# A change to a kernel

A Trainium2 kernel in raw Bass. Each change is traced through the code before it is run; then its result is given, and at the end why.

## The inputs

From the reference program:

~~~python
kernel_name = 'mk_decoder_postln_d1_seqx_r2_2adac8'
~~~

The reference program's inputs, by name, type and shape:

~~~text
x: float32 [16, 224, 512]
ctx_1024: float32 [16, 750, 512]
L0_attn_ln_gamma: float32 [512]
L0_attn_ln_beta: float32 [512]
L0_attn_w_qkv: float32 [512, 3072]
L0_attn_w_out: float32 [1024, 512]
L0_attn_log_temp: float32 [1]
L0_xattn_Wq: float32 [512, 512]
L0_xattn_bq: float32 [512]
L0_xattn_Wk: float32 [512, 512]
L0_xattn_bk: float32 [512]
L0_xattn_Wv: float32 [512, 512]
L0_xattn_bv: float32 [512]
L0_xattn_We: float32 [512, 512]
L0_xattn_be: float32 [512]
L0_ffn_ln1_weight: float32 [512]
L0_ffn_ln1_bias: float32 [512]
L0_ffn_ln2_weight: float32 [512]
L0_ffn_ln2_bias: float32 [512]
L0_ffn_qkv_weight: float32 [768, 512]
L0_ffn_proj_weight: float32 [512, 512]
L0_ffn_router_weight: float32 [512, 8]
L0_ffn_moe_w1: float32 [8, 512, 1024]
L0_ffn_moe_w2: float32 [8, 1024, 512]
~~~

## The kernel

This version passes the check below. Parts that the changes do not touch are left out, as marked.

~~~python
import math
from contextlib import ExitStack, contextmanager
import concourse.bass as bass
from concourse import mybir
F32 = mybir.dt.float32
BF16 = mybir.dt.bfloat16
I32 = mybir.dt.int32
U32 = mybir.dt.uint32
I16 = mybir.dt.int16
I8 = mybir.dt.int8
ALU = mybir.AluOpType
ACT = mybir.ActivationFunctionType
AX = mybir.AxisListType
RMAX = bass.bass_isa.ReduceOp.max
# ... lines 15 to 17 left out
P = 128
NB, NS, D = 16, 224, 512
T = NB * NS
TT = T // P
KC = D // P
H1, DH1 = 16, 64
IN1 = H1 * DH1
# ... lines 25 to 30 left out
LG = 4
FLOOR = -0.5 + 2.0 ** -17
# ... lines 33 to 35 left out
def phase(nc, prefix, *names):
# ... lines 37 to 41 left out
            def _(pool):
                for s in sems:
                    pool.sem_clear(s)
class Chain:
    def __init__(self, eng, sem, base=0):
        self.eng, self.sem, self.base, self.n = eng, sem, base, 0
    def link(self, ins):
        ins.then_inc(self.sem, 1)
        self.n += 1
        self.eng.wait_ge(self.sem, self.base + self.n)
def pot_scale(nc, ch, m, s, inv, t):
    v = nc.vector
    ch.link(v.tensor_scalar(t[:, 0:1], m, 1e-8, None, ALU.max))
    ch.link(v.tensor_scalar(t[:, 1:2].bitcast(I32), t[:, 0:1].bitcast(I32), 0x7F800000, None, ALU.bitwise_and))
    ch.link(v.tensor_scalar(t[:, 2:3], t[:, 1:2], 127.0 / 64.0, t[:, 0:1], ALU.mult, ALU.is_lt))
    ch.link(v.tensor_scalar(t[:, 3:4], t[:, 1:2], 1.0 / 64.0, None, ALU.mult))
    ch.link(v.tensor_scalar(s, t[:, 2:3], 1.0, t[:, 3:4], ALU.add, ALU.mult))
    ch.link(v.reciprocal(inv, s))
def decoder_kernel(nc, a, out):
    V, S, G, PE = nc.vector, nc.scalar, nc.gpsimd, nc.tensor
    ctx = ExitStack()
    with ctx:
# ... lines 64 to 69 left out
        def sb(name, shape, dt=F32, st=ctx, side="low"):
# ... lines 71 to 92 left out
        fence_sem = ctx.enter_context(nc.semaphore("fence"))
        def fence(eng):
            eng.sem_inc(fence_sem)
        x_d = a["x"].rearrange("b n d -> (b n) d")
# ... lines 97 to 101 left out
        identb = own("identb", [P, P], BF16)
        ones = own("ones", [P, P])
        E, FF = 8, 1024
        CAP = math.ceil(T * 2 / E * 1.25)
        SLOTS = E * CAP
        xs_d = scratch("rows_by_slot", (SLOTS, D))
        sc = own("scales", [P, 64])
        t8 = own("scale_steps", [P, 8])
        part = own("part_max", [P, 64])
# ... lines 111 to 113 left out
        psum = ps("psum", [P, 8, D])
        names = {}
        def col(name):
            i = names.setdefault(name, len(names))
            return sc[:, i:i + 1]
        with phase(nc, "const", "zero", "id", "ch") as (zero, idn, ch), nc.Block() as block:
            @block.gpsimd
            def _(pool):
                G.memset(ident[:, :], 0.0).then_inc(zero, 1)
                G.memset(ones[:, :], 1.0)
                pool.wait_ge(zero, 1)
                G.affine_select(out=ident[:, :], in_=ident[:, :], compare_op=ALU.not_equal, fill=1.0, base=0,
                                pattern=[[-1, P]], channel_multiplier=1).then_inc(idn, 1)
            @block.vector
            def _(dve):
                dve.wait_ge(idn, 1)
                V.tensor_copy(identb[:, :], ident[:, :])
                V.memset(sc[:, :], 0.0).then_inc(ch, 1)
                V.memset(part[:, :], 0.0)
                dve.wait_ge(ch, 1)
                V.memset(col("eps"), EPS)
        def scale_of(name, partials):
            with phase(nc, "sc" + name, "red", "all", "ch") as (red_done, all_done, chs), nc.Block() as block:
                @block.vector
                def _(dve):
                    V.tensor_reduce(red[:, 0:1], partials, axis=AX.X, op=ALU.max).then_inc(red_done, 1)
                    dve.wait_ge(all_done, 1)
                    pot_scale(nc, Chain(dve, chs), red[:, 1:2], col("s_" + name), col("i_" + name), t8)
                @block.gpsimd
                def _(pool):
                    pool.wait_ge(red_done, 1)
                    G.partition_all_reduce(red[:, 1:2], red[:, 0:1], P, RMAX).then_inc(all_done, 1)
        def absolute_scale(name, partials, unit):
            with phase(nc, "ab" + name, "red", "all", "ch") as (red_done, all_done, chs), nc.Block() as block:
                @block.vector
                def _(dve):
                    V.tensor_reduce(red[:, 0:1], partials, axis=AX.X, op=ALU.max).then_inc(red_done, 1)
# ... lines 151 to 158 left out
                def _(pool):
                    pool.wait_ge(red_done, 1)
                    G.partition_all_reduce(red[:, 1:2], red[:, 0:1], P, RMAX).then_inc(all_done, 1)
# ... lines 162 to 164 left out
                def _(dve):
                    ch = Chain(dve, chs)
                    ch.link(V.tensor_copy(col(name), factors[0]))
                    for f in factors[1:]:
                        ch.link(V.tensor_scalar(col(name), col(name), f, None, ALU.mult))
        def statistics(eng, rows, stat, sts, chs, var_done, std_done):
# ... lines 171 to 182 left out
        def inverse_deviations(dve, stat, chs, var_done, std_done):
            V.tensor_copy(stat[:, :, 0], stat[:, :, 7]).then_inc(var_done, 1)
            dve.wait_ge(std_done, 1)
# ... lines 186 to 188 left out
            ch.link(V.tensor_scalar(stat[:, :, 4], stat[:, :, 7], col("eps"), -0.5, ALU.add, ALU.mult))
# ... lines 190 to 192 left out
        def deviations(act, stat, var_done, std_done):
            act.wait_ge(var_done, 1)
            S.activation(stat[:, :, 1], stat[:, :, 0], ACT.Sqrt, bias=col("eps"), scale=1.0).then_inc(std_done, 1)
        def ln_stats(prefix, rows, stat):
            with phase(nc, prefix, "st", "ch", "var", "std") as (sts, chs, var_done, std_done), nc.Block() as block:
                @block.vector
                def _(dve):
                    statistics(dve, rows, stat, sts, chs, var_done, std_done)
                @block.scalar
                def _(act):
                    deviations(act, stat, var_done, std_done)
        def normalised(prefix, rows, stat, then=None, measured=False):
            per = 1 if then is None else 1 + then.steps
            with phase(nc, prefix, "st", "ch", "var", "std") as (sts, chs, var_done, std_done), nc.Block() as block:
                @block.vector
                def _(dve):
                    if not measured:
                        statistics(dve, rows, stat, sts, chs, var_done, std_done)
                    with dve.Fori(0, TT // LG) as i:
                        ch = Chain(dve, chs, i * per + (0 if measured else 6))
                        tiles = [rows[:, bass.ts(i * LG + q, 1), :].rearrange("p a d -> p (a d)") for q in range(LG)]
                        for q, tile in enumerate(tiles):
                            at = stat[:, bass.ts(i * LG + q, 1), :].rearrange("p a d -> p (a d)")
                            done = V.tensor_scalar(tile, tile, at[:, 6:7], at[:, 2:3], ALU.subtract, ALU.mult)
                        ch.link(done)
                        if then is not None:
                            then(dve, ch, i, tiles)
                        assert ch.n == per
                @block.scalar
                def _(act):
                    if not measured:
                        deviations(act, stat, var_done, std_done)
        L1 = ExitStack()
        open_arena("arena_1", SBUF, L1)
# ... lines 227 to 283 stand in the diff
                    ch.link(V.tensor_copy(n, ni))
                    ch.link(V.scalar_tensor_tensor(r, n, -0.693359375, x, ALU.mult, ALU.add))
                    ch.link(V.scalar_tensor_tensor(r, n, 2.12194440e-4, r, ALU.mult, ALU.add))
                    ch.link(V.tensor_scalar(p, r, 1.0 / 5040, 1.0 / 720, ALU.mult, ALU.add))
                    for c in (1.0 / 120, 1.0 / 24, 1.0 / 6, 0.5, 1.0, 1.0):
                        ch.link(V.tensor_scalar(p, p, r, c, ALU.mult, ALU.add))
                    ch.link(V.tensor_scalar(t8[:, 1:2], n, 127.0, 8388608.0, ALU.add, ALU.mult))
                    ch.link(V.tensor_copy(t8[:, 2:3].bitcast(I32), t8[:, 1:2]))
                    ch.link(V.tensor_scalar(p, p, t8[:, 2:3], 4096.0, ALU.mult, ALU.mult))
                    ch.link(V.tensor_copy(ni, p))
                    ch.link(V.tensor_copy(t8[:, 3:4], ni))
# ... lines 295 to 377 stand in the diff
            NPAIR = H1 // 2
            PIECES = ((0, 2), (2, 4), (4, 6), (6, NBLK))
            UN = 2 * len(PIECES)
            lv = sb("qk_levels", [P, 2, 2, D], I16, st)
            dmx = sb("dots_max_by_pair_and_batch", [P, NPAIR * NB], F32, st)
            def piece(m):
                p, i = divmod(m, UN)
                return p + (NPAIR if i >= len(PIECES) else 0), PIECES[i % len(PIECES)]
            def in_order(products_of, dots_of):
                for m in range(UN):
                    products_of(m)
                for p in range(NPAIR):
                    for i in range(UN):
                        if p + 1 < NPAIR:
                            products_of((p + 1) * UN + i)
                        for b in range(i * NB // UN, (i + 1) * NB // UN):
                            dots_of(p, b)
            with phase(nc, "qd", "mm", "lv", "mv", "dm", "mt", "cl") as (mm_done, lv_ready, moved, d_mm, max_taken, cleared), nc.Block() as block:
                @block.tensor
                def _(pe):
                    def products_of(m):
                        oc, (lo, hi) = piece(m)
                        if m >= 2:
                            pe.wait_ge(lv_ready, m - 1)
                        for k in range(KC):
                            for j in range(lo, hi):
                                last = PE.matmul(psum[:, 2 * (m % 2) + j - lo, :], qkvw_q[:, k, oc * P:(oc + 1) * P], hT[:, k, j * D:(j + 1) * D],
                                                 start=(k == 0), stop=(k == KC - 1))
                        last.then_inc(mm_done, 1)
                    def dots_of(p, b):
                        d = p * NB + b
                        if b == 0:
                            pe.wait_ge(moved, p * UN + UN)
                        if d >= 2:
                            pe.wait_ge(max_taken, d - 1)
# ... lines 413 to 421 left out
                def _(dve):
                    def products_of(m):
                        oc, (lo, hi) = piece(m)
                        dve.wait_ge(mm_done, m + 1)
                        if m >= 2:
                            dve.wait_ge(moved, m - 1)
                        V.tensor_scalar(lv[:, m % 2, 0:hi - lo, :], psum[:, 2 * (m % 2):2 * (m % 2) + hi - lo, :], col("off_qkv"), col("c_qkv"),
                                        ALU.add, ALU.mult).then_inc(lv_ready, 1)
                    def dots_of(p, b):
# ... lines 431 to 433 left out
                        V.tensor_reduce(dmx[0:HALF, d:d + 1], psum[0:HALF, at:at + 2, 0:2 * NS], axis=AX.XY, op=ALU.max,
                                        apply_absolute_value=True).then_inc(max_taken, 1)
# ... lines 436 to 439 left out
                def _(act):
                    for m in range(NPAIR * UN):
                        oc, (lo, hi) = piece(m)
                        act.wait_ge(lv_ready, m + 1)
                        S.copy(qk[:, oc, lo * D:hi * D], lv[:, m % 2, 0:hi - lo, :].rearrange("p a n -> p (a n)")).then_inc(moved, 1)
# ... lines 445 to 448 left out
            with phase(nc, "vq", "mm", "lv", "vr", "lf", "s0", "s1") as (mm_done, lv_ready, v_ready, lv_free, st0, st1), nc.Block() as block:
                stored = (st0, st1)
                @block.tensor
                def _(pe):
                    with pe.Fori(0, 2 * NB // 2) as pair:
                        i = pair * 2
                        for u in range(2):
# ... lines 456 to 461 left out
                            last.then_inc(mm_done, 1)
                @block.vector
                def _(dve):
                    dve.sem_inc(lv_ready, 2)
                    with dve.Fori(0, 2 * NB // 2) as pair:
                        i = pair * 2
                        for u in range(2):
                            dve.wait_ge(mm_done, i + u + 1)
# ... lines 470 to 484 left out
                def _(sp):
                    with sp.Fori(0, 2 * NB // 2) as pair:
                        i = pair * 2
                        for u in range(2):
                            sp.wait_ge(lv_free, i + u + 3)
                            sp.dma_start(v_d[bass.ds(i + u, 1)].rearrange("a p n -> p (a n)"), vb[:, u, :]).then_inc(stored[u], 16)
                    for s in stored:
                        sp.wait_ge(s, 16 * (NB + 1))
# ... lines 493 to 512 left out
            def _(dve):
                ch = Chain(dve, chs)
                ch.link(V.tensor_scalar(col("minus_s_d"), col("s_d"), -1.0, None, ALU.mult))
                ch.link(V.tensor_scalar(col("minus_c_d"), col("c_d"), -1.0, None, ALU.mult))
                ch.link(V.tensor_scalar(col("below"), col("c_d"), -0.5, 0.5 - LOW, ALU.mult, ALU.add))
                ch.link(V.tensor_scalar(col("lowest"), col("s_d"), -LOW, None, ALU.mult))
        with ExitStack() as st:
# ... lines 520 to 525 left out
            with phase(nc, "dq", "g0", "g1", "us", "mm", "fr", "ch", "lv", "ac", "ex", "rs", "s0", "s1") as (
# ... lines 527 to 542 left out
                def _(dve):
                    dve.sem_inc(bank_free, 2)
                    with dve.Fori(0, NB // 2) as pair:
                        i = pair * 2
                        for u in range(2):
                            dve.wait_ge(stored[u], pair * 16 + 16)
                            for hg in range(NG):
# ... lines 550 to 554 left out
                                raw = group_psum(hg).rearrange("p h (a n) -> p h a n", a=2)
# ... lines 556 to 566 left out
                def _(act):
                    act.sem_inc(exp_done, 2)
                    with act.Fori(0, NB // 2) as pair:
                        i = pair * 2
                        for u in range(2):
                            for hg in range(NG):
# ... lines 573 to 575 left out
                                for j in range(2 * HG):
                                    h = hg * HG + j // 2
                                    last = S.activation(junk[:, hg % 2, j, :], d8[:, u, h, (j % 2) * NS:(j % 2 + 1) * NS], ACT.Exp,
                                                        bias=col("lowest")[0:HALF], scale=col("minus_s_d")[0:HALF],
# ... lines 580 to 610 left out
            def _(dve):
                ch = Chain(dve, chs)
                ch.link(V.reciprocal(ra[:, :, :], rsum[:, :, :]))
                ch.link(V.memset(part[:, :], 0.0))
                ch.link(V.tensor_reduce(part[0:HALF, 0:1], ra[:, :, :], axis=AX.XY, op=ALU.max))
# ... lines 616 to 618 left out
            def _(dve):
                V.tensor_scalar(ra[:, :, :], ra[:, :, :], col("i_a")[0:HALF], None, ALU.mult)
                V.memset(col("minus_aoff"), -AOFF)
        OT = ExitStack()
        oT = sb("out_ints_T", [P, IN1 // P, T], F32, OT, "high")
        with ExitStack() as st:
# ... lines 625 to 642 left out
            with phase(nc, "av", "l0", "l1", "sm", "ex", "ab", "tr", "at", "pv", "kp") as (
# ... lines 644 to 648 left out
                def _(sp):
                    with sp.Fori(0, NB // 2) as pair:
                        for u in range(2):
# ... lines 652 to 655 left out
                            sp.dma_start(d8[:, u, :, :].rearrange("p h n -> p (h n)"),
                                         d_d[bass.ds(b, 1)].rearrange("a p n -> p (a n)")).then_inc(loaded[u], 16)
                            sp.dma_start(vb[:, u, :, :], v_d[bass.ds(b * 2, 2)].rearrange("a p n -> p a n")).then_inc(loaded[u], 16)
                @block.scalar
                def _(act):
                    def keep(b, pr):
                        n = b * NP + pr
                        act.wait_ge(pv_done, n + 1 + 2 * NP)
                        S.copy(oT[:, pr, bass.ts(b, NS)], psum[:, 4 + pr % 4, 0:NS]).then_inc(kept, 1)
                    def body(b, u, first):
                        act.wait_ge(loaded[u], load_count(b, u))
                        for pr in range(NP):
                            n = b * NP + pr
                            act.wait_ge(a_ready, n + 1)
                            S.activation(e[:, pr % 2, :, :], d8[:, u, 2 * pr:2 * pr + 2, :], ACT.Exp, bias=col("lowest")[0:HALF],
                                         scale=col("minus_s_d")[0:HALF]).then_inc(exp_done, 1)
                            if not (first and pr < KEEP):
                                keep(b if pr >= KEEP else b - 1, (pr - KEEP) % NP)
                    act.sem_inc(kept, 4)
                    act.sem_inc(exp_done, 2 * NP)
# ... lines 676 to 679 left out
                def _(dve):
                    def move(b, pr):
                        n = b * NP + pr
                        dve.wait_ge(tr_ready, n + 1)
                        dve.wait_ge(pv_done, n + 2 * NP - 1)
                        V.tensor_scalar(moved_to(pr), moved_psum(pr), col("minus_aoff")[0:HALF], None, ALU.add).then_inc(aT_ready, 1)
                    def body(b, u, first):
                        fence(dve)
                        V.tensor_copy(ra_b[:, u, :], ra[:, bass.ts(b, 1), :].rearrange("p a n -> p (a n)")).then_inc(small, 1)
                        dve.wait_ge(small, b + 1)
                        for pr in range(NP):
                            n = b * NP + pr
                            dve.wait_ge(exp_done, n + 1 + 2 * NP)
                            if not (first and pr < 2):
                                dve.wait_ge(tr_ready, n - 1)
# ... lines 695 to 702 left out
                    dve.sem_inc(a_ready, 2)
# ... lines 704 to 706 left out
                def _(pe):
# ... lines 708 to 717 left out
                    def body(b, u, first):
                        pe.wait_ge(loaded[u], load_count(b, u))
                        for pr in range(NP):
# ... lines 721 to 723 left out
                                pe.wait_ge(aT_ready, n - 1)
                            for j in range(2):
                                for mt in range(2):
                                    for half in range(2):
                                        at = j * 2 * NS + mt * NS + half * HALF
                                        last = PE.transpose(psum[0:HALF, pr % 2, :].bitcast(BF16)[:, at:at + HALF],
                                                            ab[:, pr % 2, j, half * NS + mt * HALF:half * NS + (mt + 1) * HALF],
                                                            identb[0:HALF, 0:HALF])
                            last.then_inc(tr_ready, 1)
                            if not (first and pr < 1):
                                values(b if pr >= 1 else b - 1, u if pr >= 1 else 1 - u, (pr - 1) % NP)
                    pe.sem_inc(pv_done, 2 * NP)
                    loop1(pe, body)
                    values(NB - 1, (NB - 1) % 2, NP - 1)
        with phase(nc, "om", "ch") as (chs,), nc.Block() as block:
            @block.vector
            def _(dve):
                for k in range(IN1 // P):
                    V.tensor_reduce(part[:, k:k + 1], oT[:, k, :], axis=AX.X, op=ALU.max, apply_absolute_value=True)
# ... lines 743 to 749 stand in the diff
                @block.vector
                def _(dve):
                    def largest(c):
                        dve.wait_ge(mm_done, c + 1)
                        V.tensor_reduce(part[:, c:c + 1], psum[:, c % 2 * LG:(c % 2 + 1) * LG, :], axis=AX.XY, op=ALU.max,
                                        apply_absolute_value=True).then_inc(max_taken, 1)
                    for c in range(NCH1):
                        rows = slice(c * LG * P, (c + 1) * LG * P)
                        if c >= 1:
                            dve.wait_ge(oq_ready, c)
                        V.tensor_scalar(lv[:, :, :], oT[:, :, rows], col("off_o"), col("c_o"), ALU.add, ALU.mult).then_inc(levelled, 1)
                        dve.wait_ge(levelled, c + 1)
                        V.tensor_copy(oq[:, :, rows], lv[:, :, :]).then_inc(oq_ready, 1)
                        if c >= 1:
                            largest(c - 1)
                    largest(NCH1 - 1)
                @block.tensor
                def _(pe):
                    for c in range(NCH1):
                        pe.wait_ge(oq_ready, c + 1)
                        if c >= 2:
                            pe.wait_ge(max_taken, c - 1)
                        for t in range(LG):
                            n = c * LG + t
                            for k in range(IN1 // P):
                                last = PE.matmul(psum[:, c % 2 * LG + t, :], oq[:, k, n * P:(n + 1) * P], outw_q[:, k, :],
                                                 start=(k == 0), stop=(k == IN1 // P - 1))
                        last.then_inc(mm_done, 1)
# ... lines 778 to 780 left out
        with ExitStack() as st:
            X = sb("x_rows", [P, TT, D], F32, st)
            ylv = sb("y_levels", [P, LG, D], I16, st)
            stat = sb("ln_stat", [P, TT, 8], F32, st)
            pieces = sb("ln_parts_of_rows", [P, TT, 6], F32, st)
            with phase(nc, "yl", "mm", "yr", "ch", "var", "std", "rdy", "nrm", "o", *[f"x{i}" for i in range(NCH1)]) as (
                    mm_done, y_read, chs, var_done, std_done, scale_ready, normed, rows_out, *x_in), nc.Block() as block:
                def chunk(i):
                    return slice(i * LG, (i + 1) * LG)
# ... lines 790 to 792 left out
                def _(sp):
                    for i in range(NCH1):
                        sp.dma_start(X[:, chunk(i), :], rows_of_x(x_d, i)).then_inc(x_in[i], 16)
                    for i in range(NCH1):
                        sp.wait_ge(normed, i + 1)
                        sp.dma_start(rows_of_x(x1_d, i), X[:, chunk(i), :]).then_inc(rows_out, 16)
                    sp.wait_ge(rows_out, 16 * NCH1)
                @block.tensor
                def _(pe):
                    for n in range(TT):
                        if n >= 8:
                            pe.wait_ge(y_read, n - 7)
                        for k in range(IN1 // P):
                            last = PE.matmul(psum[:, n % 8, :], oq[:, k, n * P:(n + 1) * P], outw_q[:, k, :],
                                             start=(k == 0), stop=(k == IN1 // P - 1))
                        last.then_inc(mm_done, 1)
                @block.vector
                def _(dve):
                    ch = Chain(dve, chs)
                    def scales(i):
                        at = stat[:, chunk(i), :]
                        dve.wait_ge(std_done, i + 1)
# ... lines 815 to 818 left out
                        V.scalar_tensor_tensor(at[:, :, 5], at[:, :, 6], -1.0, at[:, :, 2], ALU.mult, ALU.mult).then_inc(scale_ready, 1)
                    for i in range(NCH1):
                        tiles = range(i * LG, (i + 1) * LG)
                        for t in tiles:
                            dve.wait_ge(mm_done, t + 1)
                            V.tensor_scalar(ylv[:, t % LG, :], psum[:, t % 8, :], col("off_y"), col("c_y"), ALU.add, ALU.mult).then_inc(y_read, 1)
                        dve.wait_ge(y_read, (i + 1) * LG)
                        dve.wait_ge(x_in[i], 16)
# ... lines 827 to 835 left out
                        V.tensor_scalar(stat[:, chunk(i), 4], stat[:, chunk(i), 7], col("eps"), -0.5, ALU.add, ALU.mult).then_inc(var_done, 1)
                        if i >= 1:
                            scales(i - 1)
                    dve.wait_ge(var_done, NCH1)
                    scales(NCH1 - 1)
                @block.scalar
                def _(act):
                    def normalise(i):
                        act.wait_ge(scale_ready, i + 1)
# ... lines 845 to 868 left out
        bias = sb("bias_qk_by_partition", [P, 2, NG2], F32, L2)
# ... lines 870 to 878 left out
        inv = sb("inverse_sums", [P, NS], F32, L2)
# ... lines 880 to 884 left out
            W = {n: sb(f"W{n}", [P, KC, D], F32, st) for n in "qkv"}
# ... lines 886 to 897 left out
                def _(act):
                    act.wait_ge(w_in, 16 * 8)
                    for n in "qkv":
                        S.copy(Wh[n][:, :, :], W[n][:, :, :]).then_inc(high, 1)
                @block.tensor
                def _(pe):
                    pe.wait_ge(w_in, 16 * 8)
                    for k in range(KC):
                        last = PE.matmul(psum[0:HALF, 0, :], bvT[:, k:k + 1].broadcast_to([P, HALF]), We[:, k, :], start=(k == 0), stop=(k == KC - 1))
                    last.then_inc(be_mm, 1)
                @block.vector
                def _(dve):
                    V.memset(nmx[:, :, :, :], 0.0)
                    V.memset(onesb[:, :], 1.0)
                    dve.wait_ge(be_mm, 1)
                    V.tensor_tensor(be[:, :], psum[0:HALF, 0, :], be[:, :], ALU.add)
                    for i, n in enumerate("qkv"):
                        dve.wait_ge(high, i + 1)
                        V.tensor_tensor(Wl[n][:, :, :], W[n][:, :, :], Wh[n][:, :, :].bitcast(F32), ALU.subtract)
# ... lines 917 to 949 left out
        with phase(nc, "x2", "c", "x", "y0", "y1", "yb", "cmm", "chi", "clo", "qmm", "qmv", "kmm", "kmv", "vmm", "vmv", "rmm", "rfr", "nmx", "tmm", "tmv",
# ... lines 951 to 1025 left out
            def _(pe):
# ... lines 1027 to 1032 left out
                def unit(kind, i, at, b, u):
# ... lines 1034 to 1050 left out
                    elif kind == Q:
                        pe.wait_ge(c_rest, b * NC2 + NC2)
                        cols = slice(i * P, (i + 1) * P)
                        three(psum[:, at, 0:NS], lambda k: Wh["q"][:, k, cols], lambda k: Wl["q"][:, k, cols],
                              lambda k: x1T_h[:, k, :], lambda k: x1T_l[:, k, :]).then_inc(q_mm, 1)
                    elif kind == K:
                        pe.wait_ge(c_rest, b * NC2 + MT)
                        cols = slice(i // 2 * P, (i // 2 + 1) * P)
# ... lines 1059 to 1113 left out
                def values(u, g, t):
                    for s in range(2):
                        mt = 2 * t + s
# ... lines 1117 to 1333 left out
        with ExitStack() as st:
# ... lines 1335 to 1341 left out
            dev3 = sb("deviations", [P, NG3 + 3, 3, LG], F32, st)
# ... lines 1343 to 1359 left out
            score, expo, raw, xT2 = (work[:, i, :] for i in range(4))
            raw = raw.rearrange("p (t d) -> p t d", t=LG)
# ... lines 1362 to 1366 left out
            ints = aoT[:, :, :, :].rearrange("p t j n -> p (t j) n")
            ids = ints[:, 0:5, :].bitcast(I32)
            idf, rank_f = ints[:, 5:10, :], ints[:, 10:12, :]
            with phase(nc, "a3", "w", "pr", "wb", "w2", "io", "pp", "wm", "wv", *[f"x{i}" for i in range(RING)], "ln", "xm", "xv", "qm", "qv", "km", "kv", "vm", "vv",
# ... lines 1371 to 1374 left out
                x_in = (xi0, xi1, xi2, xi3)
# ... lines 1376 to 1424 left out
                def _(pe):
# ... lines 1426 to 1442 left out
                    def bank_free(*u):
# ... lines 1444 to 1539 left out
                def _(act):
# ... lines 1541 to 1555 left out
                    def deviations(n):
                        act.wait_ge(var_done, n + 1)
                        lo, hi = columns(n)
                        S.activation(dev3[:, n, lo:hi, :], var3[:, n, lo:hi, :], ACT.Sqrt).then_inc(std_done, 1)
# ... lines 1560 to 1614 left out
                def _(dve):
# ... lines 1616 to 1646 left out
                    def inverse(n):
                        lo, hi = columns(n)
# ... lines 1649 to 1655 left out
                    def normed(g):
# ... lines 1657 to 1735 left out
        with ExitStack() as st:
# ... lines 1737 to 1746 left out
            r2 = sb("rank_of_choice", [P, 3, TT * 2], F32, st)
# ... lines 1748 to 1761 left out
                def _(act):
                    act.wait_ge(diff, 1)
                    S.activation(e2[:, 1, :], e2[:, 0, :], ACT.Exp).then_inc(exp2_done, 1)
                @block.tensor
                def _(pe):
                    pe.wait_ge(counted, 1)
                    PE.matmul(psum[:, 0, 0:E], earlier_p[:, :], total[:, :], start=True, stop=True).then_inc(ranked, 1)
# ... lines 1769 to 1832 left out
        with phase(nc, "mo", "w1", "w2", "h1", "h2", "r1", "r2", "g0", "g1", "tm", "th", "tr", "fm", "ge", "gh", "gr",
# ... lines 1834 to 1836 left out
            g_in, stored = (g_in0, g_in1), (st0, st1)
# ... lines 1838 to 1854 left out
            def rows_of(table, e, q):
                of_expert = table.rearrange("(e c) d -> e c d", c=CAP)[bass.ds(e, 1)].rearrange("a c d -> (a c) d")
                at = q * BR
                split = at + (BT - 1) * P
                return (of_expert[at:split, :].rearrange("(t p) d -> p t d", p=P),
                        of_expert[split:split + tile_rows(q, BT - 1), :])
# ... lines 1861 to 1893 left out
            def _(pe):
# ... lines 1895 to 1910 left out
                def body(e, v, q, b, u, more):
# ... lines 1912 to 1914 left out
                    for f in range(NF):
# ... lines 1916 to 1919 left out
                        cols = slice(f * P, (f + 1) * P)
# ... lines 1921 to 2026 left out
        with ExitStack() as st:
            AHEAD = 8
            NCH = TT // LG
# ... lines 2030 to 2037 left out
                def chunk(i):
                    return slice(i * LG, (i + 1) * LG)
                @block.sync
                def _(sp):
                    for i in range(NCH):
                        sp.dma_start(xf[:, chunk(i), :], base_d.rearrange("(p g) d -> p g d", p=P)[:, chunk(i), :]).then_inc(x_in[i], 16)
                    for i in range(NCH):
                        sp.wait_ge(normed, i + 1)
                        for j in range(NJ):
                            sp.dma_start(by_rows(out_d, i * LG, LG)[j], xf[j * NB:(j + 1) * NB, chunk(i), :]).then_inc(rows_out, 16)
                    sp.wait_ge(rows_out, 16 * NCH * NJ)
                @block.gpsimd
                def _(pool):
                    for i in range(TT):
                        if i >= AHEAD:
                            pool.wait_ge(used, (i - AHEAD) // LG + 1)
                        for k in range(2):
                            pool.indirect_dma_start(out=yg[:, i % AHEAD, k, :], out_offset=None, in_=y_d[:, :],
                                                    in_offset=bass.IndirectOffsetOnAxis(ap=slot_r[:, i, k:k + 1], axis=0),
                                                    bounds_check=SLOTS - 1, oob_is_err=False).then_inc(g_in[i % AHEAD], 16)
# ... lines 2058 to 2085 left out
                        V.tensor_scalar(fstat[:, chunk(i), 4], fstat[:, chunk(i), 7], col("eps"), -0.5, ALU.add, ALU.mult).then_inc(var_done, 1)
# ... lines 2087 to 2116 left out
~~~

## The check

Each version is built for the chip and then run in the instruction-level simulator with its race detector on. The run must end, and the outputs must be finite and agree with the reference within bounds. A version can fail by a data race, a semaphore race, a deadlock, NaN or inf, wrong values, a read of memory that it has not written, or a refusal by the build. The simulator fills memory that was never written with NaN and refuses most reads of bytes that still belong to an earlier tile. The race detector takes semaphore waits and drains, with what follows from them, as order. Queue order serves between TensorE's matmuls and transposes, except in the row-tile case below; on another engine it does not order a compute instruction's write after an earlier compute instruction's read, whatever the distance. It also counts as data races, when nothing orders them, two engines on one PSUM bank and 32-partition quadrant, reads included; two matmuls from different row tiles of one tiling mode into one bank and quadrant; and two Pool instructions in which different Q7 cores both read or both write the same 16 partitions, the cores being counted from each operand's start partition. A wait on an engine's compute instruction covers its earlier compute instructions. Most reads of SBUF or PSUM bytes last written under another tensor's name are refused, padding included.

## Change 1, to the kernel above

~~~diff
--- before.py
+++ after.py
@@ -227,57 +227,127 @@
         outw_q = sb("w_out_ints", [P, IN1 // P, D], BF16, L1)
         L1a = ExitStack()
         qkvw_q = sb("w_qkv_ints", [P, KC, 3 * IN1], BF16, L1a)
-        hT = sb("h_ints_T", [P, KC, T], BF16, L1a)
-        gbq = sb("gamma_beta_q", [P, 2, D], F32, L1a)
+        NCH1 = TT // LG
+        IO = IN1 // P
+        def cols(*ns):
+            first = [names.setdefault(n, len(names)) for n in ns]
+            assert first == list(range(first[0], first[0] + len(ns)))
+            return sc[:, first[0]:first[0] + len(ns)]
+        def pot_scales(ch, m, s, inv, t):
+            ch.link(V.tensor_scalar(t[:, 0], m, 1e-8, None, ALU.max))
+            ch.link(V.tensor_scalar(t[:, 1].bitcast(I32), t[:, 0].bitcast(I32), 0x7F800000, None, ALU.bitwise_and))
+            ch.link(V.scalar_tensor_tensor(t[:, 2], t[:, 1], 127.0 / 64.0, t[:, 0], ALU.mult, ALU.is_lt))
+            ch.link(V.tensor_scalar(t[:, 3], t[:, 1], 1.0 / 64.0, None, ALU.mult))
+            ch.link(V.scalar_tensor_tensor(s, t[:, 2], 1.0, t[:, 3], ALU.add, ALU.mult))
+            ch.link(V.reciprocal(inv, s))
         LX = ExitStack()
         X = sb("x_rows", [P, TT, D], F32, LX, "high")
         stat = sb("ln_stat", [P, TT, 8], F32, LX, "high")
         with ExitStack() as st:
             qkvw = sb("w_qkv", [P, KC, 3 * IN1], F32, st)
-            outw = sb("w_out", [P, IN1 // P, D], F32, st)
+            outw = sb("w_out", [P, IO * D], F32, st)
             gb = sb("gamma_beta", [P, 2, D], F32, st)
-            lv = sb("levels", [P, 3 * IN1], I16, st)
-            with phase(nc, "wl", "x", "w", "o", "g", "st", "ch", "var", "std") as (
-                    x_in, w_in, o_in, g_in, sts, chs, var_done, std_done), nc.Block() as block:
+            gbq = sb("gamma_beta_q", [P, 2, D], F32, st)
+            glv = sb("gamma_beta_levels", [P, 2, D], I16, st)
+            lv = sb("weight_levels", [P, 2, IO * D], I16, st)
+            pieces = sb("ln_parts_of_rows", [P, TT, 6], F32, st)
+            maxima = sb("maxima_by_partition", [P, 2, 8], F32, st)
+            steps = sb("scale_steps_of_two", [P, 4, 2], F32, st)
+            with phase(nc, "s1", "g", "o", "r1", "r2", "r3", "a1", "a2", "a3", "var", "std", "rdy", "nrm", "wl", "wc", "ch",
+                       *[f"x{i}" for i in range(NCH1)], *[f"w{k}" for k in range(KC)]) as (
+                    g_in, o_in, gb_red, w_red, h_red, gb_all, w_all, h_all, var_done, std_done, scale_ready, normed, w_levelled, w_cast, chs, *ins), nc.Block() as block:
+                x_in, w_in = ins[:NCH1], ins[NCH1:]
+                def chunk(i):
+                    return slice(i * LG, (i + 1) * LG)
                 @block.sync
                 def _(sp):
-                    sp.dma_start(X[:, :, :], x_d.rearrange("(t p) d -> p t d", p=P)).then_inc(x_in, 16)
-                    sp.dma_start(qkvw[:, :, :], a["L0_attn_w_qkv"].rearrange("(k p) n -> p k n", p=P)).then_inc(w_in, 16)
-                    sp.dma_start(outw[:, :, :], a["L0_attn_w_out"].rearrange("(k p) n -> p k n", p=P)).then_inc(o_in, 16)
                     sp.dma_start(gb[:, 0, :], a["L0_attn_ln_gamma"].partition_broadcast(P)).then_inc(g_in, 16)
                     sp.dma_start(gb[:, 1, :], a["L0_attn_ln_beta"].partition_broadcast(P)).then_inc(g_in, 16)
                     sp.dma_start(col("temp_log"), a["L0_attn_log_temp"].partition_broadcast(P)).then_inc(g_in, 16)
+                    for i in range(NCH1):
+                        sp.dma_start(X[:, chunk(i), :], x_d.rearrange("(t p) d -> p t d", p=P)[:, chunk(i), :]).then_inc(x_in[i], 16)
+                    for k in range(KC):
+                        sp.dma_start(qkvw[:, k, :], a["L0_attn_w_qkv"].rearrange("(k p) n -> p k n", p=P)[:, k, :]).then_inc(w_in[k], 16)
+                    sp.dma_start(outw[:, :].rearrange("p (k n) -> p k n", k=IO), a["L0_attn_w_out"].rearrange("(k p) n -> p k n", p=P)).then_inc(o_in, 16)
+                @block.gpsimd
+                def _(pool):
+                    pool.wait_ge(gb_red, 1)
+                    G.partition_all_reduce(maxima[:, 1, 0:2], maxima[:, 0, 0:2], P, RMAX).then_inc(gb_all, 1)
+                    pool.wait_ge(w_red, 1)
+                    G.partition_all_reduce(maxima[:, 1, 2:4], maxima[:, 0, 2:4], P, RMAX).then_inc(w_all, 1)
+                    pool.wait_ge(h_red, 1)
+                    G.partition_all_reduce(maxima[:, 1, 4:5], maxima[:, 0, 4:5], P, RMAX).then_inc(h_all, 1)
                 @block.scalar
                 def _(act):
-                    deviations(act, stat, var_done, std_done)
-                @block.vector
-                def _(dve):
-                    dve.wait_ge(x_in, 16)
-                    statistics(dve, X, stat, sts, chs, var_done, std_done)
-                    dve.wait_ge(g_in, 48)
-                    for j in range(2):
-                        V.tensor_reduce(part[:, j:j + 1], gb[:, j, :], axis=AX.X, op=ALU.max, apply_absolute_value=True)
-                    dve.wait_ge(w_in, 16)
-                    V.tensor_reduce(part[:, 2:3], qkvw[:, :, :], axis=AX.XY, op=ALU.max, apply_absolute_value=True)
-                    dve.wait_ge(o_in, 16)
-                    V.tensor_reduce(part[:, 3:4], outw[:, :, :], axis=AX.XY, op=ALU.max, apply_absolute_value=True)
-            scale_of("gamma", part[:, 0:1])
-            scale_of("beta", part[:, 1:2])
-            scale_of("wqkv", part[:, 2:3])
-            scale_of("wout", part[:, 3:4])
-            with phase(nc, "wq", "ch") as (chs,), nc.Block() as block:
+                    act.wait_ge(var_done, 1)
+                    S.activation(stat[:, :, 1], stat[:, :, 7], ACT.Sqrt, bias=col("eps"), scale=1.0).then_inc(std_done, 1)
+                    act.wait_ge(scale_ready, 1)
+                    for i in range(NCH1):
+                        for t in range(i * LG, (i + 1) * LG):
+                            done = S.activation(X[:, t, :], X[:, t, :], ACT.Identity, bias=stat[:, t, 5:6], scale=stat[:, t, 2:3])
+                        done.then_inc(normed, 1)
+                    for k in range(KC):
+                        act.wait_ge(w_levelled, k + 1)
+                        S.copy(qkvw_q[:, k, :], lv[:, k % 2, 0:3 * IN1]).then_inc(w_cast, 1)
+                    act.wait_ge(w_levelled, KC + 1)
+                    S.copy(outw_q[:, :, :].rearrange("p k n -> p (k n)"), lv[:, KC % 2, :]).then_inc(w_cast, 1)
                 @block.vector
                 def _(dve):
                     ch = Chain(dve, chs)
+                    dve.wait_ge(g_in, 48)
+                    for j in range(2):
+                        done = V.tensor_reduce(maxima[:, 0, j:j + 1], gb[:, j, :], axis=AX.X, op=ALU.max, apply_absolute_value=True)
+                    done.then_inc(gb_red, 1)
+                    for i in range(NCH1):
+                        dve.wait_ge(x_in[i], 16)
+                        for t in range(i * LG, (i + 1) * LG):
+                            done = V.bn_stats(pieces[:, t, :], X[:, t, :])
+                        ch.link(done)
+                        for t in range(i * LG, (i + 1) * LG):
+                            done = V.bn_aggr(stat[:, t, 6:8], pieces[:, t, :])
+                    ch.link(done)
+                    dve.sem_inc(var_done, 1)
+                    dve.wait_ge(gb_all, 1)
+                    pot_scales(ch, maxima[:, 1, 0:2], cols("s_gamma", "s_beta"), cols("i_gamma", "i_beta"), steps)
                     for j, n in enumerate(("gamma", "beta")):
-                        ch.link(V.tensor_scalar(lv[:, 0:D], gb[:, j, :], col("i_" + n), None, ALU.mult))
-                        ch.link(V.tensor_scalar(gbq[:, j, :], lv[:, 0:D], col("s_" + n), None, ALU.mult))
-                    for k in range(KC):
-                        ch.link(V.tensor_scalar(lv[:, :], qkvw[:, k, :], col("i_wqkv"), None, ALU.mult))
-                        ch.link(V.tensor_copy(qkvw_q[:, k, :], lv[:, :]))
-                    for k in range(IN1 // P):
-                        ch.link(V.tensor_scalar(lv[:, 0:D], outw[:, k, :], col("i_wout"), None, ALU.mult))
-                        ch.link(V.tensor_copy(outw_q[:, k, :], lv[:, 0:D]))
+                        done = V.tensor_scalar(glv[:, j, :], gb[:, j, :], col("i_" + n), None, ALU.mult)
+                    ch.link(done)
+                    for j, n in enumerate(("gamma", "beta")):
+                        done = V.tensor_scalar(gbq[:, j, :], glv[:, j, :], col("s_" + n), None, ALU.mult)
+                    ch.link(done)
+                    dve.wait_ge(std_done, 1)
+                    ch.link(V.reciprocal(stat[:, :, 2], stat[:, :, 1]))
+                    ch.link(V.tensor_tensor(stat[:, :, 3], stat[:, :, 2], stat[:, :, 2], ALU.mult))
+                    ch.link(V.tensor_scalar(stat[:, :, 4], stat[:, :, 7], col("eps"), -0.5, ALU.add, ALU.mult))
+                    ch.link(V.tensor_tensor(stat[:, :, 3], stat[:, :, 3], stat[:, :, 4], ALU.mult))
+                    ch.link(V.scalar_tensor_tensor(stat[:, :, 2], stat[:, :, 3], 1.5, stat[:, :, 2], ALU.add, ALU.mult))
+                    V.scalar_tensor_tensor(stat[:, :, 5], stat[:, :, 6], -1.0, stat[:, :, 2], ALU.mult, ALU.mult).then_inc(scale_ready, 1)
+                    def scaled(i):
+                        dve.wait_ge(normed, i + 1)
+                        x = X[:, chunk(i), :]
+                        ch.link(V.tensor_tensor(x, x, gbq[:, 0, :].unsqueeze(1).broadcast_to([P, LG, D]), ALU.mult))
+                        ch.link(V.tensor_tensor(x, x, gbq[:, 1, :].unsqueeze(1).broadcast_to([P, LG, D]), ALU.add))
+                        ch.link(V.tensor_reduce(part[:, 8 + i:9 + i], x, axis=AX.XY, op=ALU.max, apply_absolute_value=True))
+                    for i in range(KC):
+                        scaled(i)
+                        dve.wait_ge(w_in[i], 16)
+                        ch.link(V.tensor_reduce(part[:, i:i + 1], qkvw[:, i, :], axis=AX.X, op=ALU.max, apply_absolute_value=True))
+                    dve.wait_ge(o_in, 16)
+                    ch.link(V.tensor_reduce(maxima[:, 0, 3:4], outw[:, :], axis=AX.X, op=ALU.max, apply_absolute_value=True))
+                    V.tensor_reduce(maxima[:, 0, 2:3], part[:, 0:KC], axis=AX.X, op=ALU.max).then_inc(w_red, 1)
+                    scaled(KC)
+                    dve.wait_ge(w_all, 1)
+                    pot_scales(ch, maxima[:, 1, 2:4], cols("s_wqkv", "s_wout"), cols("i_wqkv", "i_wout"), steps)
+                    for k in range(2):
+                        V.tensor_scalar(lv[:, k, 0:3 * IN1], qkvw[:, k, :], col("i_wqkv"), None, ALU.mult).then_inc(w_levelled, 1)
+                    for i in range(KC + 1, NCH1):
+                        scaled(i)
+                    V.tensor_reduce(maxima[:, 0, 4:5], part[:, 8:8 + NCH1], axis=AX.X, op=ALU.max).then_inc(h_red, 1)
+                    for k in range(2, KC):
+                        dve.wait_ge(w_cast, k - 1)
+                        V.tensor_scalar(lv[:, k % 2, 0:3 * IN1], qkvw[:, k, :], col("i_wqkv"), None, ALU.mult).then_inc(w_levelled, 1)
+                    dve.wait_ge(h_all, 1)
+                    pot_scale(nc, ch, maxima[:, 1, 4:5], col("s_h"), col("i_h"), t8)
                     x, n, r, p = col("temp_log"), col("temp_n"), col("temp_r"), col("temp")
                     ni = t8[:, 0:1].bitcast(I32)
                     ch.link(V.tensor_scalar(ni, x, 1.4426950408889634, None, ALU.mult))
@@ -295,83 +365,89 @@
                     ch.link(V.tensor_scalar(t8[:, 4:5], t8[:, 3:4], p, None, ALU.is_gt))
                     ch.link(V.tensor_scalar(t8[:, 3:4], t8[:, 3:4], t8[:, 4:5], 1.0 / 4096.0, ALU.subtract, ALU.mult))
                     ch.link(V.tensor_copy(p, t8[:, 3:4]))
+                    dve.wait_ge(w_cast, KC - 1)
+                    V.tensor_scalar(lv[:, KC % 2, :], outw[:, :], col("i_wout"), None, ALU.mult).then_inc(w_levelled, 1)
+        hT = sb("h_ints_T", [P, KC, T], BF16, L1a)
+        NBLK = T // D
+        GROUPS = ((0, 4), (4, NBLK))
+        NOC = 3 * IN1 // P
+        OCS = 3
+        SETS = NOC // OCS
         with ExitStack() as st:
-            def gamma_beta(dve, ch, i, tiles):
-                for j, op in enumerate((ALU.mult, ALU.add)):
-                    for tile in tiles:
-                        done = V.tensor_tensor(tile, tile, gbq[:, j, :], op)
-                    ch.link(done)
-                fence(dve)
-                ch.link(V.tensor_reduce(part[:, bass.ts(i, LG)], X[:, bass.ts(i, LG), :], axis=AX.X, op=ALU.max, apply_absolute_value=True))
-            gamma_beta.steps = 3
-            normalised("ln", X, stat, gamma_beta, measured=True)
-            scale_of("h", part[:, 0:TT])
             lv = sb("h_levels", [P, 2, D], I16, st)
             hb = sb("h_ints", [P, 2, D], BF16, st)
-            with phase(nc, "hq", "ch", "hr", "tr", "pf") as (chs, h_ready, tr_ready, bank_free), nc.Block() as block:
+            zeros = sb("zeros", [P, D], F32, st)
+            with phase(nc, "hq", "z", "zd", "hl", "hb", "tr", "tm", "mm", "mt") as (
+                    zero, zeroed, levelled, h_ready, tr_ready, hT_ready, mm_done, max_taken), nc.Block() as block:
+                @block.gpsimd
+                def _(pool):
+                    G.memset(zeros[:, :], 0.0).then_inc(zero, 1)
+                @block.sync
+                def _(sp):
+                    sp.wait_ge(zero, 1)
+                    sp.dma_start(xs_d.rearrange("(p a) d -> p a d", p=P), zeros[:, :].unsqueeze(1).broadcast_to([P, SLOTS // P, D])).then_inc(zeroed, 16)
+                    sp.wait_ge(zeroed, 16)
+                def in_order(rows_of, set_of):
+                    for t in range(LG):
+                        rows_of(t)
+                    for j in range(NBLK):
+                        for i in range(SETS):
+                            set_of(j, i)
+                            if i % 2 == 1 and j + 1 < NBLK:
+                                rows_of((j + 1) * LG + i // 2)
                 @block.vector
                 def _(dve):
-                    with dve.Fori(0, TT // 2) as pair:
-                        i = pair * 2
-                        for u in range(2):
-                            ch = Chain(dve, chs, i + u)
-                            dve.wait_ge(bank_free, i + u + 1)
-                            ch.link(V.tensor_scalar(lv[:, u, :], X[:, bass.ts(i + u, 1), :].rearrange("p a d -> p (a d)"), col("i_h"), FLOOR, ALU.mult, ALU.add))
-                            V.tensor_copy(hb[:, u, :], lv[:, u, :]).then_inc(h_ready, 1)
+                    def rows_of(n):
+                        if n >= 2:
+                            dve.wait_ge(h_ready, n - 1)
+                        V.tensor_scalar(lv[:, n % 2, :], X[:, n, :], col("i_h"), FLOOR, ALU.mult, ALU.add).then_inc(levelled, 1)
+                    def set_of(j, i):
+                        m = j * SETS + i
+                        dve.wait_ge(mm_done, m + 1)
+                        at = 2 + OCS * (m % 2)
+                        V.tensor_reduce(part[:, m:m + 1], psum[:, at:at + OCS, :], axis=AX.XY, op=ALU.max, apply_absolute_value=True).then_inc(max_taken, 1)
+                    in_order(rows_of, set_of)
+                @block.scalar
+                def _(act):
+                    def ints(n):
+                        act.wait_ge(levelled, n + 1)
+                        if n >= 2:
+                            act.wait_ge(tr_ready, n - 1)
+                        S.copy(hb[:, n % 2, :], lv[:, n % 2, :]).then_inc(h_ready, 1)
+                    def moved(n):
+                        act.wait_ge(tr_ready, n + 1)
+                        S.copy(hT[:, :, n * P:(n + 1) * P], psum[:, n % 2, :].bitcast(BF16)[:, 0:D].rearrange("p (k n) -> p k n", k=KC)).then_inc(hT_ready, 1)
+                    for n in range(TT):
+                        ints(n)
+                        if n % LG >= 1:
+                            moved(n - 1)
+                        if n % LG == LG - 1:
+                            moved(n)
                 @block.tensor
                 def _(pe):
-                    with pe.Fori(0, TT // 2) as pair:
-                        i = pair * 2
-                        for u in range(2):
-                            pe.wait_ge(h_ready, i + u + 1)
+                    def rows_of(n):
+                        pe.wait_ge(h_ready, n + 1)
+                        if n >= 2:
+                            pe.wait_ge(hT_ready, n - 1)
+                        for k in range(KC):
+                            last = PE.transpose(psum[:, n % 2, :].bitcast(BF16)[:, k * P:(k + 1) * P], hb[:, n % 2, k * P:(k + 1) * P], identb[:, :])
+                        last.then_inc(tr_ready, 1)
+                    def set_of(j, i):
+                        m = j * SETS + i
+                        if i == 0:
+                            pe.wait_ge(hT_ready, j * LG + LG)
+                        if m >= 2:
+                            pe.wait_ge(max_taken, m - 1)
+                        for c in range(OCS):
+                            oc = i * OCS + c
                             for k in range(KC):
-                                last = PE.transpose(psum[:, u, :].bitcast(BF16)[:, k * P:(k + 1) * P], hb[:, u, k * P:(k + 1) * P], identb[:, :])
-                            last.then_inc(tr_ready, 1)
-                @block.scalar
-                def _(act):
-                    act.sem_inc(bank_free, 2)
-                    with act.Fori(0, TT // 2) as pair:
-                        i = pair * 2
-                        for u in range(2):
-                            act.wait_ge(tr_ready, i + u + 1)
-                            S.copy(hT[:, :, bass.ts(i + u, P)], psum[:, u, :].bitcast(BF16)[:, 0:D].rearrange("p (k n) -> p k n", k=KC)).then_inc(bank_free, 1)
+                                last = PE.matmul(psum[:, 2 + OCS * (m % 2) + c, :], qkvw_q[:, k, oc * P:(oc + 1) * P], hT[:, k, j * D:(j + 1) * D],
+                                                 start=(k == 0), stop=(k == KC - 1))
+                        last.then_inc(mm_done, 1)
+                    in_order(rows_of, set_of)
         LX.close()
-        NBLK = T // D
-        GROUPS = ((0, 4), (4, NBLK))
-        def qkv_products(pe, oc, lo, hi):
-            for k in range(KC):
-                for j in range(lo, hi):
-                    last = PE.matmul(psum[:, j, :], qkvw_q[:, k, bass.ts(oc, P)], hT[:, k, j * D:(j + 1) * D],
-                                     start=(k == 0), stop=(k == KC - 1))
-            return last
-        NOC = 3 * IN1 // P
-        with ExitStack() as st, phase(nc, "qm", "mm", "fr", "z", "zd") as (mm_done, bank_free, zero, zeroed), nc.Block() as block:
-            zeros = sb("zeros", [P, D], F32, st)
-            @block.gpsimd
-            def _(pool):
-                G.memset(zeros[:, :], 0.0).then_inc(zero, 1)
-            @block.sync
-            def _(sp):
-                sp.wait_ge(zero, 1)
-                sp.dma_start(xs_d.rearrange("(p a) d -> p a d", p=P), zeros[:, :].unsqueeze(1).broadcast_to([P, SLOTS // P, D])).then_inc(zeroed, 16)
-                sp.wait_ge(zeroed, 16)
-            @block.tensor
-            def _(pe):
-                with pe.Fori(0, NOC) as oc:
-                    for g, (lo, hi) in enumerate(GROUPS):
-                        pe.wait_ge(bank_free, oc * 2 + g + 1)
-                        qkv_products(pe, oc, lo, hi).then_inc(mm_done, 1)
-            @block.vector
-            def _(dve):
-                dve.sem_inc(bank_free, 2)
-                with dve.Fori(0, NOC) as oc:
-                    for g, (lo, hi) in enumerate(GROUPS):
-                        dve.wait_ge(mm_done, oc * 2 + g + 1)
-                        fence(dve)
-                        V.tensor_reduce(part[:, bass.ds(oc * 2 + g, 1)], psum[:, lo:hi, :], axis=AX.XY, op=ALU.max,
-                                        apply_absolute_value=True).then_inc(bank_free, 1)
         products("raw", [col("s_h"), col("s_wqkv")])
-        absolute_scale("qkv", part[:, 0:2 * NOC], "raw")
+        absolute_scale("qkv", part[:, 0:NBLK * SETS], "raw")
         QK = ExitStack()
         qk = sb("qk_ints_T", [P, 2 * IN1 // P, T], BF16, QK, "high")
         with ExitStack() as st:
@@ -743,7 +819,6 @@
         products("out_raw", [col("s_a"), col("s_qkv")])
         absolute_scale("o", part[:, 0:IN1 // P], "out_raw")
         oq = sb("out_levels_T", [P, IN1 // P, T], BF16, L1)
-        NCH1 = TT // LG
         with ExitStack() as st:
             lv = sb("out_levels", [P, IN1 // P, LG * P], I16, st)
             with phase(nc, "ow", "lv", "oq", "mm", "ym") as (levelled, oq_ready, mm_done, max_taken), nc.Block() as block:
~~~

### Trace

1. Hunks in order.
 - Setup: `hT` moves later, `gbq` moves into `st`; new `cols`, `pot_scales`, `NCH1`=7, `IO`=8.
 - Phase "wl", the five `scale_of` calls, "wq" and `normalised("ln", ...)` become one phase "s1". It touches X, stat, gb, qkvw, outw, pieces, maxima, steps, glv, lv, gbq, qkvw_q, outw_q, part, `sc` and t8, with 26 semaphores.
 - The end of "s1" gains the `outw` levelling.
 - Phase "hq" is rewritten and absorbs "qm": transposes in banks 0-1, products in banks 2-7, maxima in part[:, 0:56], zeros to xs_d.
 - `qkv_products` and "qm" are removed; `absolute_scale` reads `part[:, 0:NBLK * SETS]`.
 - A later `NCH1` definition is removed.

2. Names and counts. T=3584, TT=28, KC=4, NBLK=7, NOC=24, OCS=3, SETS=8. The "s1" list has 15 fixed names, then 7 x and 4 w; the tuple has 15 names plus `*ins`, split at 7. "hq" has 8 names for 8 targets. `cols("s_gamma", "s_beta")` meets fresh names, since only "eps" and "temp_log" can precede it, so `first` is consecutive; the same holds for the i_ pair, then for the wqkv/wout pairs. `NCH1` is now defined earlier in the same function, so the "ow" and "yl" uses still resolve.

3. Space in "s1". Large items per partition: X 57344, stat 896, qkvw 49152, outw 16384, gb 4096, gbq 4096, glv 2048, lv 16384, pieces 672, maxima and steps 96, outw_q 8192, qkvw_q 24576: 183936 bytes. The earlier set was 199552 bytes with hT and the old lv. The peak falls. hT (28672) comes only after `st` closes, above qkvw_q, so stack order holds.

4. "s1" start on Vector. `dve.wait_ge(g_in, 48)` is the full sum of three DMAs. Two reduces fill maxima[:, 0, 0:2]; the second raises gb_red, which covers the first. Pool writes maxima[:, 1, 0:2]. Later Pool reduces use columns 2:4 and 4:5, all starting at partition 0, so no core reads or writes another core's partitions. Each is also behind a Vector wait on the previous one (`gb_all` before w_red, `w_all` before h_red).

5. Statistics. Chunk i waits x_in[i] at 16, four `bn_stats` fill pieces, `ch.link(done)` completes them, then `bn_aggr` writes stat 6:8. The final link waits for the last aggregate before `dve.sem_inc(var_done, 1)`. Could that bare increment run early? The link's `wait_ge` stands before it on the Vector queue, so it cannot. ACT reads column 7 and writes column 1; Vector touches neither until `std_done`.

6. `pot_scales`. t rows are [P,2]; m and s are [P,2]. `(t1*127/64) < t0`, then `(t2+1)*t3`: the same arithmetic as `pot_scale`, with tensors in place of pointer scalars. Every instruction is linked, so the second call may reuse `steps`. gbq = glv*s is written after a link on glv; glv is I16 as the former lv was.

7. Normalisation factors. stat2 = 1/std; stat3 = stat2²; stat4 = -0.5(var+eps); stat3*stat4; stat2 = (stat3+1.5)*stat2; stat5 = -mean*stat2 raises scale_ready. All but the last are linked, so each read follows its writer. ACT forms x*stat2 + stat5, equal to (x-mean)*stat2 up to rounding. ACT overwrites X after scale_ready, which is behind the links on all `bn_stats` reads.

8. `scaled(i)`. It waits `normed` i+1; the fourth activation of the chunk carries the increment. Multiply, add and reduce are linked. Calls are i=0..3 in the loop, then 4, then 5 and 6: seven chunks, part[:, 8..14]. qkvw maxima use part[:, 0..3], disjoint. The reduce of part[:, 0:KC] follows links on all four; w_red also covers the outw maximum in column 3, whose place matches s_wout. The h reduce reads 8:15 after all seven links.

9. Weight levels through lv's two slots. Vector writes k=0 and 1 freely; k=2 waits w_cast 1, k=3 waits 2, outw (slot 0) waits 3, which is the cast of k=2. ACT waits w_levelled 1,2,3,4,5 in that order. Is there a cycle? ACT normalises all seven chunks before casting, and none of those waits on Vector after scale_ready; Vector's first w_cast wait comes after `scaled(6)`. No cycle. Widths are 3072 and 4096 of 4096, written before each read. The int16 levels, at most about 128 in size, are exact in BF16.

10. h scale. `h_all` precedes `pot_scale` on t8, and the temperature code then reuses t8 through linked instructions. The printed tail is linked; the left-out lines 284-294 are unchanged and use the same `ch`.

11. "hq" startup. Vector writes lv for 0, 1, then row 2 waits h_ready 1. ACT does ints(0), ints(1), moved(0), ints(2), moved(1), ints(3), moved(2), moved(3). PE row 2 waits hT_ready 1, supplied by moved(0), which needs tr_ready 1; ints(2) needs tr_ready 1. Row 3 needs hT_ready 2 from moved(1). Then set(0,0) needs hT_ready 4, which moved(3) gives.

12. "hq" middle trip. PE issues sets 0, 1 and then row 4; Vector takes maxima 0, 1 and then levels row 4 (h_ready 3 is met). ACT ints(4) needs levelled 5 and tr_ready 3; ACT defers moved(4) to n=5. Could row 5 starve? PE row 5 comes after set 3, and needs h_ready 6 and hT_ready 4, both met: ints(5) precedes moved(4). Row 6 needs hT_ready 5 from moved(4); row 7 needs 6 from moved(5). moved(7) meets tr_ready 8, then set(1,0) needs hT_ready 8. The last rows, 24..27, are interleaved in j=5; j=6 issues sets alone, m=48..55. No deadlock.

13. Banks and reuse. Set m uses banks 2-4 or 5-7; set m waits max_taken m-1, so set m-2 has been read. Transposes of row n use bank n%2 after moved(n-2). The Trainium skill's PSUM page makes two engines on one bank and quadrant an error; no pair overlaps here. Each product bank holds one group with start at k=0, so no second clear breaks an open sum. hb[:, n%2] is rewritten after tr_ready n-1, lv after h_ready n-1. ACT writes hT columns of block j+1 while PE reads block j, disjoint.

14. Results. part gets 56 of its 64 columns, covering 7 blocks by 24 output slices (8 sets of 3): the same global maximum as before. zeros: Pool memset, sp waits `zero`, DMA, waits 16 before the tensor closes; SLOTS/P = 70. `qkv_products` has no printed remaining use; lines 456-461 are left out, though they end in `last.then_inc`.

15. Weighing. No fault stands. The riskiest new access is the interleaved transpose/product pipeline, PE writing banks 0-1 and ACT emptying them, closed by `pe.wait_ge(hT_ready, n - 1)` and by ACT's extra `moved(n)` at the fourth row. The normalisation rounding moves a few levels at most. A pass is forecast.

Verdict before the run: it passes the check (chance of passing: 85 in 100).

### Result

The version passed the check. It also gave the right result on a Trainium2 chip.

## Why change 1 passed

A near version deadlocked:

~~~text
DeadlockException: Deadlock detected!
simulate(): machine quiescent with 52 timeline(s) still parked — deadlock:
  core 0 I-1696: parked on SemWait { wait: SyncWait { sync_type: semaphore, id: 97, ant_name: Some("barrier_Pool_Activation_PE_DVE_SP_release"), wait_mode: sem_ge_imm, wait_value: Some(1), wait_reg: None }, receive_overhead_ns: 0 }
  core 0 I-1698: parked on SemWait { wait: SyncWait { sync_type: semaphore, id: 96, ant_name: Some("barrier_Pool_Activation_PE_DVE_SP_gather"), wait_mode: sem_ge_imm, wait_value: Some(4), wait_reg: None }, receive_overhead_ns: 8 }
[cut]
~~~

From that version to this one:

~~~diff
--- before.py
+++ after.py
@@ -420,7 +420,8 @@
                     for n in range(TT):
                         ints(n)
-                        if n >= 1:
+                        if n % LG >= 1:
                             moved(n - 1)
-                    moved(TT - 1)
+                        if n % LG == LG - 1:
+                            moved(n)
                 @block.tensor
                 def _(pe):
~~~

The place most easily broken is the end of each group of four rows in "hq". ACT makes `ints(n)` and empties `moved(n - 1)` one row late. Row 4 is levelled only after product sets 0 and 1, because `in_order` puts `rows_of((j + 1) * LG + i // 2)` behind `set_of(j, i)`. PE's set 0 waits `pe.wait_ge(hT_ready, j * LG + LG)`, that is 4, which needs `moved(3)`.

The near version delayed that too: `if n >= 1: moved(n - 1)` put `moved(3)` after `ints(4)`. Then ACT waits `levelled` 5, Vector waits `mm_done` 1 before it can level row 4, PE waits `hT_ready` 4, and that increment lies behind ACT's own wait: a closed cycle. Its message reports a quiescent machine and shows only parked waits on two barrier semaphores. Those are likely other engines at barriers; the printed part of the message names none of the three waits, so the tie comes from the differing lines.

Here `if n % LG == LG - 1: moved(n)` issues `moved(3)` before `ints(4)`, and `if n % LG >= 1` keeps it from running twice. The rule, from the code, is that a queue stopped at a wait cannot issue the increment another engine needs in order to satisfy that wait.

The trace in hindsight. The forecast was right, and by the real cause. Steps 11 and 12 decided it: step 11 lists `moved(3)` straight after `moved(2)` and gives set 0 its `hT_ready` 4, and step 12 repeats the check for row 7 with set(1,0). Step 15 names the extra `moved(n)` as the closing line. One remark is false: step 10 calls lines 284-294 left out, yet they are printed. They are unchanged and every instruction in them is linked through `ch`, so the step's conclusion holds.

Step 14 rested on left-out lines that might still have used `qkv_products`. The pass settles that as far as the check reaches, and also the rounding doubt in step 15. The chip run gave the right result, which is separate evidence from the simulator pass.

To carry over. When two phases are merged so that one engine empties rows a step late while another holds back later rows behind products of the current group, check at each group's end that the last emptying is issued before the wait for the next group's first row.
